# A change to a kernel

A Trainium2 kernel in raw Bass. Each change is traced through the code before it is run; then its result is given, and at the end why.

## The inputs

From the reference program:

~~~python
kernel_name = 'mk_cond_resid_d2_seqx_r4_ea204d'
_drawn_inputs = setup_inputs
def setup_inputs(seed: int=0):
    np.random.seed(seed)
    _w = jnp.asarray
    def _rec_inputs():
        import jax
        import jax.numpy as jnp
        _rk = jax.random.key(seed)
        x = -0.000125 + 0.9999 * jax.random.normal(jax.random.fold_in(_rk, 1), (16, 256, 512), jnp.float32)
        _lenS = 256 - jax.random.randint(jax.random.fold_in(_rk, 7), (16,), 0, max(1, 256 // 4) + 1, jnp.int32)
        _lenS2 = 256 - jax.random.randint(jax.random.fold_in(_rk, 8), (16,), 0, max(1, 256 // 4) + 1, jnp.int32)
        cond_2048 = 0.000782532 + 0.100527 * jax.random.normal(jax.random.fold_in(_rk, 11), (16, 512), jnp.float32)
        return (x, cond_2048)
    x, cond_2048 = _rec_inputs()
    def _L0_cond_setup():
        import jax, jax.numpy as jnp
        import numpy as np
        key = jax.random.key(seed)
        k1, k2 = jax.random.split(key)
        B, T, C, K = (4, 1024, 512, 4)
        x = jax.random.normal(k1, (B, T, C), dtype=jnp.float32)
        w = jax.random.normal(k2, (K, 1, C), dtype=jnp.float32) * 0.1
        return {'x': x, 'w': w}
    _L0_cond_all = _L0_cond_setup()
    _L0_cond_in = {k: v for k, v in _L0_cond_all.items() if k in ()}
    del _L0_cond_all
    def _L1_cond_setup():
        import jax, jax.numpy as jnp
        import numpy as np
        B, T, D = (16, 128, 512)
        key = jax.random.key(seed)
        k0, k1, k2, k3 = jax.random.split(key, 4)
        scale = 1.0 / np.sqrt(D)
        return {'initial_state': jax.random.normal(k0, (B, D), jnp.float32), 'inputs': jax.random.normal(k1, (B, T, D), jnp.float32), 'W_ih': jax.random.normal(k2, (D, 3 * D), jnp.float32) * scale, 'W_hh': jax.random.normal(k3, (D, 3 * D), jnp.float32) * scale, 'b_ih': jnp.zeros((3 * D,), jnp.float32), 'b_hh': jnp.zeros((3 * D,), jnp.float32)}
    _L1_cond_all = _L1_cond_setup()
    _L1_cond_in = {k: v for k, v in _L1_cond_all.items() if k in ('W_ih', 'W_hh', 'b_ih', 'b_hh')}
    del _L1_cond_all
    return {'x': x, 'cond_2048': cond_2048, 'L1_cond_W_ih': _L1_cond_in['W_ih'], 'L1_cond_W_hh': _L1_cond_in['W_hh'], 'L1_cond_b_ih': _L1_cond_in['b_ih'], 'L1_cond_b_hh': _L1_cond_in['b_hh']}
def setup_inputs(seed=0):
    import zlib
    import numpy as np
    out = dict(_drawn_inputs(seed))
    spreads = {'L1_cond_b_ih': (0.0, 0.1), 'L1_cond_b_hh': (0.0, 0.1)}
    factors = {}
    for name, (base, spread) in spreads.items():
        noise = np.random.default_rng([zlib.crc32(name.encode()), seed]).standard_normal(out[name].shape)
        drawn = base * np.exp(spread * noise) if base else spread * noise
        out[name] = jnp.asarray(drawn.astype(out[name].dtype))
    for name, factor in factors.items():
        out[name] = (out[name] * factor).astype(out[name].dtype)
    return out
~~~

## The kernel

This version passes the check below.

~~~python
import concourse.bass as bass
from concourse import mybir
from contextlib import ExitStack
F32 = mybir.dt.float32
BF16 = mybir.dt.bfloat16
ALU = mybir.AluOpType
ACT = mybir.ActivationFunctionType
P = 128
J, C, D = 4, 4, 32
B, T, F = 16, 256, 512
K = 16
CB = C * B
H = 2
CH = C // H
HB = CH * B
G = 2 * CH
TB = 16
NB = T // TB
PAIRS = 2
W2 = 2 * TB
LONG = [(80, 144), (144, 208), (208, 256)]
KEEP = 208
LAP = K - 1 + 64
QT = 4
NT = CH * TB // QT
TAPS = 3 * K
FEW = 4
PROD = 4
WARM = 50
M2 = T // 2
RZ, IN, END = CH * D, 3 * CH * D, 4 * CH * D
Q = 3
STORES = [(n * TB, (n + 1) * TB) for n in range(NB - 1)] + [(T - 16, T - 8), (T - 8, T - 2), (T - 2, T)]
def build(nc, x, cond, w_ih, w_hh, b_ih, b_hh, out):
    assert J * D == P
    ctx = ExitStack()
    with ctx:
        def sb(name, shape, dt=F32):
            return ctx.enter_context(nc.sbuf_tensor(name, shape, dt))
        def pb(name, n=512):
            return ctx.enter_context(nc.psum_tensor(name, [P, n], F32))
        def sem(name):
            return ctx.enter_context(nc.semaphore(name))
        def halves(name):
            return [sem(f"{name}{f}") for f in range(H)]
        x1 = sb("x1", [P, C, KEEP * B])
        xs = sb("xs", [P, C, TB * B])
        xw = [[sb(f"xw{p}{l}", [P, P // 2, 2, B]) for l in range(H)] for p in range(PAIRS)]
        tz = sb("tz", [P, H, P // 2, G * K])
        xb = sb("xb", [P, C, LAP * B])
        cpad = sb("cpad", [P, C, TAPS])
        prod = sb("prod", [P, PROD, TB * B])
        wih = sb("wih", [P, C, 3 * C, P])
        whh = sb("whh", [P, C, 3 * F])
        cnd = sb("cnd", [P, C, B])
        bih = sb("bih", [P, 3 * C])
        bhh = sb("bhh", [P, 3 * C])
        bcol = sb("bcol", [P, H, 4, CH])
        bc = sb("bc", [P, H, END])
        pre = sb("pre", [P, B])
        zeros = sb("zeros", [P, 512], BF16)
        gt = sb("gt", [P, H, G, D])
        gn = sb("gn", [P, 2, 2, H, CH, B, 2])
        rz = sb("rz", [P, H, 2, HB, 2])
        an = sb("an", [P, H, HB, 2])
        zcp = sb("zcp", [P, H, 2 * CH, B, 2])
        nzh = sb("nzh", [P, H, 2 * CH, B, 2])
        hp = sb("hp", [P, 2, 2 * C + 1, B, 2])
        pg = [[pb(f"pg{q}{f}") for f in range(H)] for q in range(Q)]
        pcv = pb("pcv", K * G * K)
        scratch = nc.dram_tensor("taps", (P, C, TAPS), F32)
        s_cnd = sem("s_cnd")
        s_small = sem("s_small")
        s_xs = sem("s_xs")
        s_wih = [sem(f"s_wih{c}") for c in range(C)]
        s_whh = [sem(f"s_whh{c}") for c in range(C)]
        s_xw = [halves(f"s_xw{p}") for p in range(PAIRS)]
        s_xb = [sem(f"s_xb{k}") for k in range(len(LONG))]
        s_scr = sem("s_scr")
        s_tz = sem("s_tz")
        s_out = [sem(f"s_out{k}") for k in range(len(STORES))]
        s_zero = sem("s_zero")
        s_clear = sem("s_clear")
        s_cp = sem("s_cp")
        s_band = sem("s_band")
        s_bits = sem("s_bits")
        s_bcol = sem("s_bcol")
        s_bc = sem("s_bc")
        s_first = sem("s_first")
        s_pr = sem("s_pr")
        s_pa = sem("s_pa")
        s_long = sem("s_long")
        s_cv = sem("s_cv")
        s_x1 = sem("s_x1")
        s_seed = halves("s_seed")
        s_gi = halves("s_gi")
        s_tin = halves("s_tin")
        s_gh = halves("s_gh")
        s_trz = halves("s_trz")
        s_tn = halves("s_tn")
        s_rz = halves("s_rz")
        s_zc = halves("s_zc")
        s_zh = halves("s_zh")
        s_an = halves("s_an")
        s_n = halves("s_n")
        s_h = halves("s_h")
        s_o = sem("s_o")
        block = ctx.enter_context(nc.Block())
        def h_of(t, c):
            return hp[:, (t + 1) % 2, 1:, :, 1].rearrange("p (c u) b -> p u c b", u=2)[:, 0, c]
        def chunks(a):
            return a.rearrange("p (c b) -> p c b", b=B)
        def x1_of(c, a, b):
            return x1[:, c, a % KEEP * B:(a % KEEP + b - a) * B]
        def window(k):
            if k % 2 == 0:
                return xb[:, :, :]
            return tz[:, :, :, :].rearrange("p l d s -> p (l d s)")[:, 0:C * LAP * B].rearrange("p (c n) -> p c n", c=C)
        def share(total, steps, t):
            a, b = steps
            return range(total * min(max(t - a, 0), b - a) // (b - a), total * min(max(t + 1 - a, 0), b - a) // (b - a))
        ROUNDS = {(0, 0): (7, 8), (0, 1): (10, 11), (1, 0): (16, 20), (1, 1): (28, 32)}
        TURNED = {(0, 0): (8, 10), (0, 1): (11, 12), (1, 0): (20, 28), (1, 1): (32, 40)}
        SPANS = [(12, 76), (76, 140), (140, 204)]
        FIRST = [(lag, c) for lag in range(FEW) for c in range(C)]
        REST = [(lag, c) for lag in range(K) for c in range(C - 1)]
        EVERY = [(lag, c) for lag in range(K) for c in range(C)]
        @block.sync
        def _(sp):
            def store(k):
                a, b = STORES[k]
                sp.wait_ge(s_o, b)
                sp.dma_start(out[:, :, a * B:b * B], x1_of(slice(None), a, b)).then_inc(s_out[k], 16)
            def load(p, l):
                for i in range(2):
                    t = W2 * p + TB * i
                    for g in range(G):
                        c, e = l * CH + g // 2, g % 2
                        sp.dma_start(xw[p][l][W2 * g:W2 * (g + 1), :, i, :],
                                     x[:, c, t * B:(t + W2) * B].rearrange("(p e) (w b) -> e w p b", e=2, b=B)[e]
                                     ).then_inc(s_xw[p][l], 16)
            def load_long(k):
                a, b = LONG[k]
                if k == 1:
                    sp.wait_ge(s_cv, 2 * PAIRS)
                if k == 2:
                    sp.wait_ge(s_long, len(EVERY))
                n = K - 1 + b - a
                sp.dma_start(window(k)[:, :, 0:n * B], x[:, :, (a - K + 1) * B:b * B]).then_inc(s_xb[k], 16)
            sp.dma_start(cnd[:, :, :], cond).then_inc(s_cnd, 16)
            sp.dma_start(xs[:, :, :], x[:, :, 0:TB * B]).then_inc(s_xs, 16)
            for c in range(C):
                sp.dma_start(wih[:, c, :, :], w_ih[:, c, :, :]).then_inc(s_wih[c], 16)
            for c in range(C):
                sp.dma_start(whh[:, c, 0:F], w_hh[:, c, 2 * F:]).then_inc(s_whh[c], 16)
                sp.dma_start(whh[:, c, F:], w_hh[:, c, 0:2 * F]).then_inc(s_whh[c], 16)
            sp.wait_ge(s_scr, 16)
            sp.wait_ge(s_band, 1)
            for l in range(H):
                for g in range(G):
                    c, e = l * CH + g // 2, g % 2
                    sp.dma_start(tz[W2 * g:W2 * (g + 1), l, :, g * K:(g + 1) * K],
                                 bass.AP(scratch, (e * C + c) * TAPS, [[1, W2], [2 * C * TAPS, P // 2], [1, K]])
                                 ).then_inc(s_tz, 16)
            load(0, 0)
            load(0, 1)
            load_long(0)
            load(1, 0)
            load(1, 1)
            store(0)
            store(1)
            load_long(1)
            store(2)
            store(3)
            store(4)
            load_long(2)
            for k in range(5, len(STORES)):
                store(k)
            for k in range(len(STORES)):
                sp.wait_ge(s_out[k], 16)
        @block.gpsimd
        def _(pool):
            pool.memset(cpad[:, :, :], 0.0).then_inc(s_cp, 1)
            pool.memset(an[:, :, :, :], 0.0).then_inc(s_zero, 1)
            pool.memset(rz[:, :, :, :, :], 0.0).then_inc(s_zero, 1)
            pool.memset(zcp[:, :, :, :, :], 0.0).then_inc(s_zero, 1)
            pool.memset(nzh[:, :, :, :, :], 0.0).then_inc(s_zero, 1)
            pool.wait_ge(s_cnd, 16)
            pool.wait_ge(s_cp, 1)
            pool.tensor_copy(cpad[:, :, K:2 * K], cnd[:, :, :]).then_inc(s_cp, 1)
            pool.wait_ge(s_cp, 2)
            pool.tensor_scalar(cpad[:, :, 2 * K - 1:2 * K], cpad[:, :, 2 * K - 1:2 * K], 1.0, None,
                               ALU.add).then_inc(s_cp, 1)
            def add_tap(lag):
                a = max(FEW, lag)
                o = x1[:, C - 1, a * B:TB * B]
                pool.wait_ge(s_pr, lag + 1)
                if lag:
                    pool.wait_ge(s_pa, lag)
                else:
                    pool.wait_ge(s_xs, 16)
                pool.tensor_tensor(o, o if lag else xs[:, C - 1, a * B:TB * B],
                                   prod[:, lag % PROD, a * B:TB * B], ALU.add).then_inc(s_pa, 1)
            for lag in range(K):
                add_tap(lag)
            pool.memset(tz[:, :, :, :], 0.0).then_inc(s_band, 1)
            def add_out(t):
                for f in range(H):
                    pool.wait_ge(s_h[f], t + 2)
                o = x1_of(slice(None), t, t + 1)
                pool.tensor_tensor(o, o, h_of(t, slice(None)), ALU.add).then_inc(s_o, 1)
            for t in range(T):
                for f in range(H):
                    pool.wait_ge(s_rz[f], t + 1)
                    pool.wait_ge(s_h[f], t + 1)
                    pool.tensor_tensor(nzh[:, f, ::2, :, 1], chunks(rz[:, f, 1, :, 1]),
                                       h_of(t - 1, slice(f * CH, (f + 1) * CH)),
                                       ALU.mult).then_inc(s_zh[f], 1)
                    if f == 0 and t:
                        add_out(t - 1)
            add_out(T - 1)
        @block.tensor
        def _(pe):
            def product(m, f, c):
                if c == 0:
                    pe.wait_ge(s_seed[f], m + 1)
                    if 2 * m < FEW:
                        pe.wait_ge(s_first, len(FIRST))
                    elif 2 * m < TB:
                        pe.wait_ge(s_first, len(FIRST) + len(REST))
                        pe.wait_ge(s_pa, K)
                    elif 2 * m < LONG[0][0]:
                        pe.wait_ge(s_x1, 2 * NT * ((2 * m - TB) // W2 + 1))
                    else:
                        pe.wait_ge(s_long, len(EVERY) * sum(a <= 2 * m for a, _ in LONG))
                for j in range(J):
                    i = pe.matmul(pg[m % Q][f][D * j:D * (j + 1), RZ:END], x1_of(c, 2 * m, 2 * m + 2),
                                  wih[:, c, :, :].rearrange("p (g k) (j d) -> p j g k d", g=3, j=J)
                                  [:, j, :, f * CH:(f + 1) * CH],
                                  start=False, stop=True, skip_group_check=True)
                if c == C - 1:
                    i.then_inc(s_gi[f], 1)
            def recur(t, f, c):
                for j in range(J):
                    i = pe.matmul(pg[t // 2 % Q][f][D * j:D * (j + 1), 0:IN],
                                  hp[:, t % 2, 2 * c + 1 - t % 2:2 * c + 3 - t % 2, :, 1].rearrange("p u b -> p (u b)"),
                                  whh[:, c, :].rearrange("p (g j f n) -> p j f g n", g=3, j=J, f=H)[:, j, f],
                                  start=False, stop=True, skip_group_check=True)
                return i
            def turn(p, l, r):
                if r == 0:
                    pe.wait_ge(s_xw[p][l], 128)
                    if p == l == 0:
                        pe.wait_ge(s_tz, 128)
                    else:
                        pe.wait_ge(s_x1, NT * (2 * p + l))
                for j in range(J):
                    i = pe.matmul(pcv[D * j:D * (j + 1), r * G * K:(r + 1) * G * K],
                                  xw[p][l][:, j * K + r, :, :].rearrange("p i b -> p (i b)"),
                                  tz[:, l, j * K + r, :], start=True, stop=True)
                if r == K - 1:
                    i.then_inc(s_cv, 1)
            pe.wait_ge(s_clear, 1)
            for q in range(Q):
                for f in range(H):
                    pe.matmul(pg[q][f][:, :], zeros[:, 0:P], zeros[:, :], start=True, stop=True).then_inc(s_bits, 1)
            for _ in range(WARM):
                pe.matmul(pcv[:, 0:512], zeros[:, 0:P], zeros[:, :], start=True, stop=True)
            for m in range(2):
                for f in range(H):
                    for c in range(C):
                        if m == f == 0:
                            pe.wait_ge(s_wih[c], 16)
                        product(m, f, c)
            for t in range(T):
                m = t // 2
                for c in range(C if t == 0 else 0):
                    pe.wait_ge(s_whh[c], 32)
                if t % 2 == 0:
                    pe.wait_ge(s_tin[0], m + 1)
                    pe.wait_ge(s_tin[1], m + 1)
                pe.wait_ge(s_h[0], t + 1)
                recur(t, 0, 0)
                recur(t, 0, 1)
                recur(t, 1, 0)
                pe.wait_ge(s_h[1], t + 1)
                recur(t, 0, 2)
                recur(t, 0, 3).then_inc(s_gh[0], 1)
                recur(t, 1, 1)
                recur(t, 1, 2)
                recur(t, 1, 3).then_inc(s_gh[1], 1)
                if m + 2 < M2:
                    for c in range(C):
                        product(m + 2, t % 2, c)
                for (p, l), steps in ROUNDS.items():
                    for r in share(K, steps, t):
                        turn(p, l, r)
        @block.scalar
        def _(act):
            def seed(m, f):
                if m < Q:
                    act.wait_ge(s_bits, 2 * Q)
                    act.wait_ge(s_bc, H)
                else:
                    act.wait_ge(s_tn[f], 2 * (m - Q) + 2)
                act.activation(pg[m % Q][f][:, 0:END], bc[:, f, :], ACT.Copy).then_inc(s_seed[f], 1)
            def tap_product(lag):
                a = max(FEW, lag)
                if lag >= PROD:
                    act.wait_ge(s_pa, lag - PROD + 1)
                act.activation(prod[:, lag % PROD, a * B:TB * B], xs[:, C - 1, (a - lag) * B:(TB - lag) * B], ACT.Copy,
                               scale=cnd[:, C - 1, K - 1 - lag:K - lag]).then_inc(s_pr, 1)
            act.dma_start(bih[:, :], b_ih).then_inc(s_small, 16)
            act.dma_start(bhh[:, :], b_hh).then_inc(s_small, 16)
            act.wait_ge(s_cp, 3)
            act.dma_start(scratch[:, :, :], cpad[:, :, :]).then_inc(s_scr, 16)
            act.wait_ge(s_xs, 16)
            for lag in range(K):
                tap_product(lag)
            act.activation(pre[:, :], cnd[:, 0, :], ACT.Sigmoid)
            for m in range(Q):
                for f in range(H):
                    seed(m, f)
            act.wait_ge(s_zero, 4)
            for t in range(T):
                u = slice(t % 2 * B, (t % 2 + 1) * B)
                for f in range(H):
                    act.wait_ge(s_trz[f], t + 1)
                    act.activation(rz[:, f, :, :, 1].rearrange("p g (c b) -> p (g c) b", b=B), gt[:, f, :, u],
                                   ACT.Sigmoid).then_inc(s_rz[f], 1)
                    act.activation(zcp[:, f, ::2, :, 1], gt[:, f, CH:, u],
                                   ACT.Sigmoid, scale=-1.0).then_inc(s_zc[f], 1)
                    act.wait_ge(s_an[f], t + 1)
                    act.activation(nzh[:, f, ::2, :, 0], chunks(an[:, f, :, 1]), ACT.Tanh).then_inc(s_n[f], 1)
                if t % 2 and t // 2 + Q < M2:
                    for f in range(H):
                        seed(t // 2 + Q, f)
        @block.vector
        def _(dve):
            def first(q):
                lag, c = FIRST[q]
                if lag:
                    dve.wait_ge(s_first, q - C + 1)
                a, b = lag, FEW
                o = x1[:, c, a * B:b * B]
                dve.scalar_tensor_tensor(o, xs[:, c, (a - lag) * B:(b - lag) * B], cnd[:, c, K - 1 - lag:K - lag],
                                         o if lag else xs[:, c, a * B:b * B], ALU.mult, ALU.add).then_inc(s_first, 1)
            def rest(q):
                lag, c = REST[q]
                if lag:
                    dve.wait_ge(s_first, len(FIRST) + q - (C - 1) + 1)
                a, b = max(FEW, lag), TB
                o = x1[:, c, a * B:b * B]
                dve.scalar_tensor_tensor(o, xs[:, c, (a - lag) * B:(b - lag) * B], cnd[:, c, K - 1 - lag:K - lag],
                                         o if lag else xs[:, c, a * B:b * B], ALU.mult, ALU.add).then_inc(s_first, 1)
            def long(k, q):
                lag, c = EVERY[q]
                a, b = LONG[k]
                if q == 0:
                    dve.wait_ge(s_xb[k], 16)
                    if b > KEEP:
                        for n in range((b - 1 - KEEP) // TB + 1):
                            dve.wait_ge(s_out[n], 16)
                if lag:
                    dve.wait_ge(s_long, len(EVERY) * k + q - C + 1)
                o, xx, n = x1_of(c, a, b), window(k), b - a
                now = xx[:, c, (K - 1) * B:(K - 1 + n) * B]
                dve.scalar_tensor_tensor(o, xx[:, c, (K - 1 - lag) * B:(K - 1 - lag + n) * B],
                                         cnd[:, c, K - 1 - lag:K - lag],
                                         o if lag else now, ALU.mult, ALU.add).then_inc(s_long, 1)
            def spread(p, l, q):
                c, a = l * CH + q // QT, q % QT * QT
                if q == 0:
                    dve.wait_ge(s_cv, 2 * p + l + 1)
                cols = pcv[:, :].rearrange("p (d x s) -> p s d x", d=K, s=K)
                lo, hi = K - 1 - a, K - 1 - a - QT
                cols = cols[:, lo:(hi if hi >= 0 else None):-1, :, 2 * (q // QT):2 * (q // QT) + 2]
                at = (2 * p + 1) * TB
                o = x1[:, c, at * B:(at + W2) * B].rearrange("p (i t b) -> p t i b", i=2, b=B)[:, a:a + QT]
                dve.transpose(o, cols).then_inc(s_x1, 1)
            def transpose_in(m, f):
                dve.wait_ge(s_gi[f], m + 1)
                dve.transpose(gn[:, m % 2, :, f, :, :, 1].rearrange("p u c b -> p c u b"),
                              pg[m % Q][f][:, IN:END]).then_inc(s_tin[f], 1)
            def transpose_rz(t, f):
                dve.wait_ge(s_gh[f], t + 1)
                dve.transpose(gt[:, f, :, :].rearrange("p c r -> p (c r)"),
                              pg[t // 2 % Q][f][:, RZ:IN]).then_inc(s_trz[f], 1)
            def transpose_n(t, f):
                dve.transpose(gn[:, t // 2 % 2, :, f, :, :, 0].rearrange("p u c b -> p c u b"),
                              pg[t // 2 % Q][f][:, 0:RZ]).then_inc(s_tn[f], 1)
            def scan_n(t, f):
                dve.wait_ge(s_rz[f], t + 1)
                dve.wait_ge(s_tn[f], t + 1)
                dve.wait_ge(s_tin[f], t // 2 + 1)
                dve.tensor_tensor_scan(an[:, f].rearrange("p n s -> p (n s)"),
                                       rz[:, f, 0].rearrange("p n s -> p (n s)"),
                                       gn[:, t // 2 % 2, t % 2, f].rearrange("p c b s -> p (c b s)"),
                                       0.0, ALU.mult, ALU.add).then_inc(s_an[f], 1)
            def scan_h(t, f):
                dve.wait_ge(s_n[f], t + 1)
                dve.wait_ge(s_zh[f], t + 1)
                dve.wait_ge(s_zc[f], t + 1)
                if t > 1:
                    dve.wait_ge(s_o, t - 1)
                a, n = 2 * f * CH + 1, 2 * CH - 1
                dve.tensor_tensor_scan(hp[:, (t + 1) % 2, a:a + n].rearrange("p c b s -> p (c b s)"),
                                       zcp[:, f, 0:n].rearrange("p c b s -> p (c b s)"),
                                       nzh[:, f, 0:n].rearrange("p c b s -> p (c b s)"),
                                       0.0, ALU.mult, ALU.add).then_inc(s_h[f], 1)
            dve.memset(zeros[:, :], 0.0).then_inc(s_clear, 1)
            dve.memset(hp[:, :, :, :, :], 0.0).then_inc(s_clear, 1)
            dve.wait_ge(s_cnd, 16)
            dve.wait_ge(s_clear, 2)
            for f in range(H):
                dve.tensor_copy(h_of(-1, slice(f * CH, (f + 1) * CH)),
                                cnd[:, f * CH:(f + 1) * CH, :]).then_inc(s_h[f], 1)
            dve.wait_ge(s_small, 32)
            dve.tensor_copy(bcol[:, :, 3, :], bih[:, 2 * C:].rearrange("p (f k) -> p f k", f=H)).then_inc(s_bcol, 1)
            dve.tensor_copy(bcol[:, :, 0, :], bhh[:, 2 * C:].rearrange("p (f k) -> p f k", f=H)).then_inc(s_bcol, 1)
            for g in range(2):
                dve.tensor_tensor(bcol[:, :, 1 + g, :], bih[:, g * C:(g + 1) * C].rearrange("p (f k) -> p f k", f=H),
                                  bhh[:, g * C:(g + 1) * C].rearrange("p (f k) -> p f k", f=H),
                                  ALU.add).then_inc(s_bcol, 1)
            dve.wait_ge(s_bcol, 4)
            for f in range(H):
                dve.transpose(bc[:, f, :].rearrange("p (k d) -> p k d", d=D),
                              bcol[:, f].rearrange("p s k -> p (s k)").unsqueeze(2).to_broadcast([P, 4 * CH, D])
                              ).then_inc(s_bc, 1)
            dve.wait_ge(s_xs, 16)
            for q in range(len(FIRST)):
                first(q)
            for q in range(len(REST)):
                rest(q)
            dve.wait_ge(s_zero, 4)
            transpose_in(0, 0)
            transpose_in(0, 1)
            for t in range(T):
                transpose_rz(t, 0)
                transpose_n(t, 0)
                scan_n(t, 0)
                transpose_rz(t, 1)
                transpose_n(t, 1)
                scan_h(t, 0)
                scan_n(t, 1)
                scan_h(t, 1)
                if t // 2 + 1 < M2:
                    transpose_in(t // 2 + 1, t % 2)
                for (p, l), steps in TURNED.items():
                    for q in share(NT, steps, t):
                        spread(p, l, q)
                for k, steps in enumerate(SPANS):
                    for q in share(len(EVERY), steps, t):
                        long(k, q)
    return nc
def kernel(x, cond_2048, L1_cond_W_ih, L1_cond_W_hh, L1_cond_b_ih, L1_cond_b_hh):
    import numpy as np
    import concourse.bacc as bacc
    from concourse.bass_utils import run_bass_kernel_spmd
    def rows(a):
        return np.ascontiguousarray(np.asarray(a).reshape(J, C, D, -1).transpose(0, 2, 1, 3).reshape(P, C, -1))
    def bias(b):
        return np.ascontiguousarray(np.asarray(b).reshape(3, J, C, D).transpose(1, 3, 0, 2).reshape(P, 3 * C))
    w_ih = rows(L1_cond_W_ih).reshape(P, C, 3, J, C, D).transpose(0, 1, 2, 4, 3, 5).reshape(P, C, 3 * C, P)
    arrays = {
        "x": rows(np.asarray(x).transpose(2, 1, 0).reshape(F, T * B)),
        "cond": rows(np.asarray(cond_2048).T),
        "w_ih": np.ascontiguousarray(w_ih),
        "w_hh": rows(L1_cond_W_hh),
        "b_ih": bias(L1_cond_b_ih),
        "b_hh": bias(L1_cond_b_hh),
    }
    nc = bacc.Bacc("TRN2", target_bir_lowering=False, num_devices=1)
    args = [nc.dram_tensor(n, a.shape, F32, kind="ExternalInput").ap() for n, a in arrays.items()]
    out = nc.dram_tensor("out", (P, C, T * B), F32, kind="ExternalOutput").ap()
    build(nc, *args, out)
    r = run_bass_kernel_spmd(nc, [arrays], core_ids=[0])
    got = r.results[0]["out"].reshape(J, D, C, T, B).transpose(4, 3, 0, 2, 1)
    return np.ascontiguousarray(got.reshape(B, T, F))
~~~

## The check

Each version is built for the chip and then run in the instruction-level simulator with its race detector on. The run must end, and the outputs must be finite and agree with the reference within bounds. A version can fail by a data race, a semaphore race, a deadlock, NaN or inf, wrong values, a read of memory that it has not written, or a refusal by the build. The simulator fills memory that was never written with NaN and refuses most reads of bytes that still belong to an earlier tile.

## Change 1, to the kernel above

~~~diff
--- before.py
+++ after.py
@@ -27,6 +27,7 @@
 FEW = 4
 PROD = 4
 WARM = 50
+LATE = 15
 M2 = T // 2
 RZ, IN, END = CH * D, 3 * CH * D, 4 * CH * D
 Q = 3
@@ -75,7 +76,7 @@
         s_wih = [sem(f"s_wih{c}") for c in range(C)]
         s_whh = [sem(f"s_whh{c}") for c in range(C)]
         s_xw = [halves(f"s_xw{p}") for p in range(PAIRS)]
-        s_xb = [sem(f"s_xb{k}") for k in range(len(LONG))]
+        s_xb = [[sem(f"s_xb{k}{c}") for c in range(C)] for k in range(len(LONG))]
         s_scr = sem("s_scr")
         s_tz = sem("s_tz")
         s_out = [sem(f"s_out{k}") for k in range(len(STORES))]
@@ -119,34 +120,50 @@
         def share(total, steps, t):
             a, b = steps
             return range(total * min(max(t - a, 0), b - a) // (b - a), total * min(max(t + 1 - a, 0), b - a) // (b - a))
-        ROUNDS = {(0, 0): (7, 8), (0, 1): (10, 11), (1, 0): (16, 20), (1, 1): (28, 32)}
-        TURNED = {(0, 0): (8, 10), (0, 1): (11, 12), (1, 0): (20, 28), (1, 1): (32, 40)}
+        ROUNDS = {(0, 0): (7, 8), (0, 1): (10, 11), (1, 0): (17, 21), (1, 1): (30, 34)}
+        TURNED = {(0, 0): (8, 10), (0, 1): (11, 12), (1, 0): (21, 30), (1, 1): (34, 43)}
         SPANS = [(12, 76), (76, 140), (140, 204)]
+        BAND = (0, 3)
+        WINDOWS = {(0, 0): (3, 6), (0, 1): (6, 9), (1, 0): (12, 16), (1, 1): (22, 27)}
+        PIECES = 4
         FIRST = [(lag, c) for lag in range(FEW) for c in range(C)]
         REST = [(lag, c) for lag in range(K) for c in range(C - 1)]
-        EVERY = [(lag, c) for lag in range(K) for c in range(C)]
+        EVERY = [(lag, c) for c in range(C) for lag in range(K)]
+        def arriving(k, c):
+            at = SPANS[k][0] + K * c
+            return (at - 3, at - 1) if k == c == 0 else (at - 10, at - 6)
         @block.sync
         def _(sp):
-            def store(k):
+            def band(q):
+                l, g = divmod(q, G)
+                c, e = l * CH + g // 2, g % 2
+                if q == 0:
+                    sp.wait_ge(s_scr, 16)
+                    sp.wait_ge(s_band, 1)
+                sp.dma_start(tz[W2 * g:W2 * (g + 1), l, :, g * K:(g + 1) * K],
+                             bass.AP(scratch, (e * C + c) * TAPS, [[1, W2], [2 * C * TAPS, P // 2], [1, K]])
+                             ).then_inc(s_tz, 16)
+            def load(p, l, q):
+                i, g = divmod(q, G)
+                t = W2 * p + TB * i
+                c, e = l * CH + g // 2, g % 2
+                sp.dma_start(xw[p][l][W2 * g:W2 * (g + 1), :, i, :],
+                             x[:, c, t * B:(t + W2) * B].rearrange("(p e) (w b) -> e w p b", e=2, b=B)[e]
+                             ).then_inc(s_xw[p][l], 16)
+            def load_long(k, c, i):
+                a, b = LONG[k]
+                if i == 0 and k == 1:
+                    sp.wait_ge(s_cv, 2 * PAIRS)
+                if i == 0 and k == 2:
+                    sp.wait_ge(s_long, K * (c + 1))
+                n = (K - 1 + b - a) * B
+                at, to = n * i // PIECES, n * (i + 1) // PIECES
+                first = (a - K + 1) * B
+                sp.dma_start(window(k)[:, c, at:to], x[:, c, first + at:first + to]).then_inc(s_xb[k][c], 16)
+            def store(k, c):
                 a, b = STORES[k]
                 sp.wait_ge(s_o, b)
-                sp.dma_start(out[:, :, a * B:b * B], x1_of(slice(None), a, b)).then_inc(s_out[k], 16)
-            def load(p, l):
-                for i in range(2):
-                    t = W2 * p + TB * i
-                    for g in range(G):
-                        c, e = l * CH + g // 2, g % 2
-                        sp.dma_start(xw[p][l][W2 * g:W2 * (g + 1), :, i, :],
-                                     x[:, c, t * B:(t + W2) * B].rearrange("(p e) (w b) -> e w p b", e=2, b=B)[e]
-                                     ).then_inc(s_xw[p][l], 16)
-            def load_long(k):
-                a, b = LONG[k]
-                if k == 1:
-                    sp.wait_ge(s_cv, 2 * PAIRS)
-                if k == 2:
-                    sp.wait_ge(s_long, len(EVERY))
-                n = K - 1 + b - a
-                sp.dma_start(window(k)[:, :, 0:n * B], x[:, :, (a - K + 1) * B:b * B]).then_inc(s_xb[k], 16)
+                sp.dma_start(out[:, c, a * B:b * B], x1_of(c, a, b)).then_inc(s_out[k], 16)
             sp.dma_start(cnd[:, :, :], cond).then_inc(s_cnd, 16)
             sp.dma_start(xs[:, :, :], x[:, :, 0:TB * B]).then_inc(s_xs, 16)
             for c in range(C):
@@ -154,30 +171,29 @@
             for c in range(C):
                 sp.dma_start(whh[:, c, 0:F], w_hh[:, c, 2 * F:]).then_inc(s_whh[c], 16)
                 sp.dma_start(whh[:, c, F:], w_hh[:, c, 0:2 * F]).then_inc(s_whh[c], 16)
-            sp.wait_ge(s_scr, 16)
-            sp.wait_ge(s_band, 1)
-            for l in range(H):
-                for g in range(G):
-                    c, e = l * CH + g // 2, g % 2
-                    sp.dma_start(tz[W2 * g:W2 * (g + 1), l, :, g * K:(g + 1) * K],
-                                 bass.AP(scratch, (e * C + c) * TAPS, [[1, W2], [2 * C * TAPS, P // 2], [1, K]])
-                                 ).then_inc(s_tz, 16)
-            load(0, 0)
-            load(0, 1)
-            load_long(0)
-            load(1, 0)
-            load(1, 1)
-            store(0)
-            store(1)
-            load_long(1)
-            store(2)
-            store(3)
-            store(4)
-            load_long(2)
-            for k in range(5, len(STORES)):
-                store(k)
+            for t in range(T):
+                sp.wait_ge(s_h[0], t + 1)
+                for q in share(2 * G, BAND, t):
+                    band(q)
+                for (p, l), steps in WINDOWS.items():
+                    for q in share(2 * G, steps, t):
+                        load(p, l, q)
+                for k in range(len(LONG)):
+                    for c in range(C):
+                        for i in share(PIECES, arriving(k, c), t):
+                            load_long(k, c, i)
+                for k, (a, b) in enumerate(STORES[:NB - 1]):
+                    for c in share(C, (b, b + C), t):
+                        store(k, c)
+                for k, (a, b) in enumerate(STORES[NB - 1:-1], NB - 1):
+                    if b == t:
+                        sp.wait_ge(s_o, b)
+                        sp.dma_start(out[:, :, a * B:b * B], x1_of(slice(None), a, b)).then_inc(s_out[k], 16)
+            a, b = STORES[-1]
+            sp.wait_ge(s_o, b)
+            sp.dma_start(out[:, :, a * B:b * B], x1_of(slice(None), a, b)).then_inc(s_out[len(STORES) - 1], 16)
             for k in range(len(STORES)):
-                sp.wait_ge(s_out[k], 16)
+                sp.wait_ge(s_out[k], 16 * (C if k < NB - 1 else 1))
         @block.gpsimd
         def _(pool):
             pool.memset(cpad[:, :, :], 0.0).then_inc(s_cp, 1)
@@ -356,13 +372,13 @@
             def long(k, q):
                 lag, c = EVERY[q]
                 a, b = LONG[k]
-                if q == 0:
-                    dve.wait_ge(s_xb[k], 16)
-                    if b > KEEP:
-                        for n in range((b - 1 - KEEP) // TB + 1):
-                            dve.wait_ge(s_out[n], 16)
+                if lag == 0:
+                    dve.wait_ge(s_xb[k][c], 16 * PIECES)
+                if q == 0 and b > KEEP:
+                    for n in range((b - 1 - KEEP) // TB + 1):
+                        dve.wait_ge(s_out[n], 16 * C)
                 if lag:
-                    dve.wait_ge(s_long, len(EVERY) * k + q - C + 1)
+                    dve.wait_ge(s_long, len(EVERY) * k + q)
                 o, xx, n = x1_of(c, a, b), window(k), b - a
                 now = xx[:, c, (K - 1) * B:(K - 1 + n) * B]
                 dve.scalar_tensor_tensor(o, xx[:, c, (K - 1 - lag) * B:(K - 1 - lag + n) * B],
@@ -430,11 +446,14 @@
             dve.wait_ge(s_xs, 16)
             for q in range(len(FIRST)):
                 first(q)
-            for q in range(len(REST)):
+            for q in range(len(REST) - LATE):
                 rest(q)
             dve.wait_ge(s_zero, 4)
             transpose_in(0, 0)
             transpose_in(0, 1)
+            transpose_in(1, 0)
+            for q in range(len(REST) - LATE, len(REST)):
+                rest(q)
             for t in range(T):
                 transpose_rz(t, 0)
                 transpose_n(t, 0)
@@ -444,8 +463,9 @@
                 scan_h(t, 0)
                 scan_n(t, 1)
                 scan_h(t, 1)
-                if t // 2 + 1 < M2:
-                    transpose_in(t // 2 + 1, t % 2)
+                m = (t + 1) // 2 + 1
+                if m < M2:
+                    transpose_in(m, 1 - t % 2)
                 for (p, l), steps in TURNED.items():
                     for q in share(NT, steps, t):
                         spread(p, l, q)
~~~

### Trace

1. The hunks, in order.
- `LATE = 15`: new constant.
- `s_xb` becomes one semaphore per (window k, chunk c), 12 in place of 3.
- `ROUNDS` and `TURNED` of pair 1 move later; `BAND`, `WINDOWS`, `PIECES`, `arriving` are new; `EVERY` becomes c-major.
- SP: `band`, `load`, `load_long` and `store` issue one DMA per call; `load_long` waits on `s_cv` or `s_long >= K*(c+1)`.
- SP: the DMAs are paced by `s_h[0] >= t+1`; final waits become 64 or 16.
- DVE `long`: waits on `s_xb[k][c] >= 64`, `s_out[n] >= 64`, `s_long >= 64k+q`.
- DVE: 15 `rest` calls move behind three `transpose_in` calls.
- DVE loop: `transpose_in(m, 1 - t % 2)` with `m = (t+1)//2 + 1`, touching `pg`, `gn`, `s_tin`.

2. Start-up: can `transpose_in(1, 0)` block before the late `rest` calls? It waits `s_gi[0] >= 2`, which is `product(1, 0, 3)`. For m = 0 and 1, `2 * m < FEW`, so `product` itself waits only for `s_first >= 16` and the seeds. ACT seeds after its tap products, which depend on Pool's `add_tap` and `xs` alone. `product(2, 0, 0)` waits `s_first >= 64`; all 48 `rest` calls are issued before DVE's loop and need nothing from PE's loop. No cycle forms.

3. New `transpose_in` order: t=0 gives (1,1), t=1 gives (2,0), t=2 gives (2,1), t=253 gives (128,0), skipped; t=252 gives (127,1), t=251 gives (127,0). Each `s_tin[f]` still counts m = 0..127 in order. PE issues `product(m+2, t%2)` at the end of step t: (2,0) at t=0, (2,1) at t=1. So (2,0) is read one step after it is issued, and `s_gi` orders it.

4. Does the earlier PSUM read meet a PE write in the same bank? `transpose_in(m, f)` reads `pg[m%3][f]`. At t=1 it reads `pg[2][0]` while PE runs `recur` on `pg[0]` or `pg[1]`. `recur(2m)` into that bank waits `s_tin[0]` and `s_tin[1] >= m+1`. `seed(m+3, f)` waits `s_tn[f] >= 2m+2`, later than the read through PE's wait and `s_gh`. The bank has one user at a time.

5. Write-after-read on `gn`. `transpose_in(2, 0)` at the end of t=1 writes `gn[:, 0, :, 0, :, :, 1]`. The last reader is `scan_n(1, 0)`, slot `1 // 2 % 2 = 0`, same step. In the old order this write came at t=2. Is the scan complete? Between the two stands `scan_h(1, 0)` with `dve.wait_ge(s_n[f], t + 1)`. ACT raises `s_n[0]` to 2 after `act.wait_ge(s_an[f], t + 1)`, and `s_an[0]` reaches 2 at the completion of `scan_n(1, 0)`. For f=1, (2,1) at t=2 follows `scan_n(1, 1)` through `scan_h(1, 1)` the same way. The chain through ACT orders both.

6. SP pacing. `s_h[0]` is 1 after the initial copy and t+2 after `scan_h(t, 0)`, so SP step t opens inside DVE step t-1.
- `band`: q 0..7 over t=0..2, 8×16 = 128, matching `s_tz >= 128`. q=0 waits `s_scr` and `s_band`, both from start-up code.
- `load`: (0,0) at t=3..5, (0,1) at 6..8, (1,0) at 12..15, (1,1) at 22..26; 8 DMAs each, 128. PE turns them at the end of t=7, 10, 17..20, 30..33. SP step 8 needs `scan_h(7, 0)`, which needs `recur(7)`, issued before the turns of step 7. Every load precedes its turn.

7. `pcv` and `s_x1`, with NT = 8. Turn (1,0) waits `s_x1 >= 16`, reached at DVE t=11. Turn (1,1) at PE t=30 waits 24: spreads (1,0) run t=21..29 after `s_cv >= 3` from PE t=20. Spreads (1,1) run t=34..42. `product` for 2m = 16 is issued at t=12 and needs 16; 2m = 48 is issued at t=44 and needs 32, reached at t=42. All producers come earlier.

8. Long windows. `share(64, span, t)` gives one q per step; chunk c starts at `at`.
- k=0: pieces at t=9,10 (c=0), 18..21, 34..37, 50..53; used at 12, 28, 44, 60. `n` = 79×16 = 1264, pieces of 316, total equal to `LAP*B`.
- k=1 overwrites `tz`: first piece t=66, behind `s_cv >= 4` from the last turn at t=33.
- k=2 overwrites `xb[:, c]`: `s_long >= 16(c+1)` is the completion of k=0's reads of chunk c. `n` = 63×16 = 1008, pieces of 252.
Each semaphore totals 64 and is waited at 64 only.

9. Chain in `long`. For lag > 0 the wait `64k+q` is the completion of q-1, same c, lag-1. At lag 0 there is no such wait, and c changes: the write goes to another chunk. Could 64k+q be met without q-1? Only 64k+q increments have been issued at that point, so the value needs all of them. PE waits 64 at t=76 (k=0 ends t=75), 128 at t=140, 192 at t=204 (ends 203). These counts are unchanged.

10. `x1` wrap. k=2 writes slots 0..47 from t=140. `(256-1-208)//16 + 1 = 3`, so DVE waits `s_out[0..2] >= 64`. Those stores issue at t=16..19, 32..35, 48..51, four DMAs each. Only the full 64 is waited on, so partial counts of DMAs in flight cannot satisfy it.

11. Stores and cycles. `store(k, c)` at SP step t ≥ b waits `s_o >= b`: `add_out(b-1)` runs in Pool step b after `s_rz[0] >= b+1`, so DVE must reach step b. Does DVE step b or the tail of b-1 need a DMA SP issues later? Long loads lead their use by at least two steps and turn loads likewise. At t=16 PE step 16 needs nothing new; (1,0) finished at t=15. k=14 (b=240) stores at t=240..243, `x1_of` at 224%208 = 16. The middle tail stores fire at t=248 and 254, the last waits `s_o >= 256`. `s_h[0]` reaches 257. Final waits: 64 for k<15, 16 after.

12. Semaphore race on paced waits? SP waits every value of `s_h[0]`, incremented in a chain by DVE alone. `s_cv >= 4` and `s_long` multiples are single-engine counts.

13. Semaphore count: 2+1+8+4+12+2+18+13+24+1 = 85, with `s_out` at 18, against 76 before. The Trainium skill page "Trainium Kernel Development and Optimization" gives 256 per core. SBUF and PSUM allocations are unchanged. New DMA operands are contiguous 2-D slices of equal dtype.

14. Late `rest` neighbours. The chain wait `16+q-2` counts `s_first` only, so the inserted transposes leave it intact. They write `gn`, the `rest` calls write `x1` slots 4..15, while the products for m = 0, 1 read slots 0..3. The ranges are disjoint.

15. No fault was found in ordering, counts or coverage. The riskiest new access is the earlier write of `gn` by `transpose_in(m, 0)`, closed by `dve.wait_ge(s_n[f], t + 1)` in `scan_h`. Second is the reload of `xb`, closed by `sp.wait_ge(s_long, K * (c + 1))`. The version is expected to pass.

Verdict before the run: it passes the check (chance of passing: 88 in 100).

### Result

The version passed the check. It also gave the right result on a Trainium2 chip.

## Why change 1 passed

A near version deadlocked:

~~~text
DeadlockException: Deadlock detected!
simulate(): machine quiescent with 54 timeline(s) still parked — deadlock:
  core 0 I-156: parked on SemWait { wait: SyncWait { sync_type: semaphore, id: 182, ant_name: Some("s_h0"), wait_mode: sem_ge_imm, wait_value: Some(31), wait_reg: None }, receive_overhead_ns: 0 }
  core 0 I-17242: parked on SemWait { wait: SyncWait { sync_type: semaphore, id: 168, ant_name: Some("s_trz0"), wait_mode: sem_ge_imm, wait_value: Some(30), wait_reg: None }, receive_overhead_ns: 8 }
[cut]
~~~

From that version to this one:

~~~diff
--- before.py
+++ after.py
@@ -121,6 +121,6 @@
             a, b = steps
             return range(total * min(max(t - a, 0), b - a) // (b - a), total * min(max(t + 1 - a, 0), b - a) // (b - a))
-        ROUNDS = {(0, 0): (7, 8), (0, 1): (10, 11), (1, 0): (17, 21), (1, 1): (28, 32)}
-        TURNED = {(0, 0): (8, 10), (0, 1): (11, 12), (1, 0): (21, 31), (1, 1): (32, 42)}
+        ROUNDS = {(0, 0): (7, 8), (0, 1): (10, 11), (1, 0): (17, 21), (1, 1): (30, 34)}
+        TURNED = {(0, 0): (8, 10), (0, 1): (11, 12), (1, 0): (21, 30), (1, 1): (34, 43)}
         SPANS = [(12, 76), (76, 140), (140, 204)]
         BAND = (0, 3)
~~~

The deciding place is the handover of `pcv` between PE and DVE. The first `turn` of (1, 1) waits `pe.wait_ge(s_x1, NT * (2 * p + l))`, which is 24, and stands in PE's program ahead of the next step's `recur`. The rule comes from the code: every spread it needs must sit in a DVE step no later than the PE step of the turn, because the next DVE step opens with its own `dve.wait_ge(s_gh[f], t + 1)` on the `recur` behind that turn.

Here `TURNED` (1, 0) is `(21, 30)`, so the eighth spread comes at t=29 and the turn, `(30, 34)`, at t=30.

The near version turned at t=28 with `(21, 31)`. By the end of DVE step 28 only 8×8//10 = 6 spreads were issued, so `s_x1` stood at 22; the last was due at t=30. PE stopped before `recur` of step 29, and DVE stopped in `transpose_rz(29, 0)`.

The message fits. `s_trz0` at 30 is ACT's wait at t=29 (I-17242, likely). `s_h0` at 31 needs `scan_h(29, 0)` and is likely SP's pacing wait at t=30 (I-156). PE's own wait is not among the printed lines.

The trace in hindsight. Step 7 decided it: the turn at t=30 needs 24 on `s_x1`, reached at t=29.

Step 7 is false in two ranges. "spreads (1,0) run t=21..29": 8×1//9 = 0 leaves t=21 empty, so they run t=22..29. "Spreads (1,1) run t=34..42": they run t=35..42. The last steps, which decide the order, are right. Step 12, "SP waits every value of `s_h[0]`": it waits 1 to 256, and the semaphore ends at 257. Step 2 overstates with "alone": ACT also waits `s_cp >= 3` before its tap products, which read `cnd`. That count comes from Pool's start-up code, so no cycle forms.

Step 15 ranked `gn` and `xb` as riskiest and left out the turn and spread timing, where the near version broke. No step rested on left-out lines. The run found no race on `gn` or `xb`.

To carry over. When a change shifts the step ranges at which two engines trade a buffer, compute from the pacing function the step of the last increment and the step of the wait. Check that the producer can reach that step without work that the waiting engine issues after its wait.
